# Band placement of the attention probabilities shared between the scalar and vector engines, with a new semaphore

A Trainium2 kernel in raw Bass, reviewed for correctness before it was run.

## The reference

~~~python
import numpy as np
import jax
import jax.numpy as jnp
def _softmax(x, axis=-1):
    return jax.nn.softmax(x, axis=axis)
def _gelu(x):
    return jax.nn.gelu(x, approximate=True)
def _silu(x):
    return jax.nn.silu(x)
def _sigmoid(x):
    return jax.nn.sigmoid(x)
def _layernorm(x, axis=-1, eps=1e-05):
    m = jnp.mean(x, axis=axis, keepdims=True)
    v = jnp.var(x, axis=axis, keepdims=True)
    return (x - m) / jnp.sqrt(v + eps)
def _scatter_add(tgt, idx, src, axis=0):
    return tgt.at[idx].add(src)
def _segment_sum(src, seg, n):
    return jax.ops.segment_sum(src, seg, n)
kernel_name = 'mk_macaron_d1_jaxref_r8_24dc01'
def setup_inputs(seed: int=0):
    np.random.seed(seed)
    _w = jnp.asarray
    def _L0_attn_setup():
        import jax, jax.numpy as jnp
        import numpy as np
        B, S, D_IN = (4, 256, 128)
        D_Q = D_K = D_V = 128
        key = jax.random.key(seed)
        ks = jax.random.split(key, 6)
        s = lambda d: 1.0 / np.sqrt(d)
        return {'x': jax.random.normal(ks[0], (B, S, D_IN), dtype=jnp.float32), 'Wk': jax.random.normal(ks[1], (D_K, D_IN), dtype=jnp.float32) * s(D_IN), 'Wq': jax.random.normal(ks[2], (D_Q, D_IN), dtype=jnp.float32) * s(D_IN), 'Wv': jax.random.normal(ks[3], (D_V, D_IN), dtype=jnp.float32) * s(D_IN), 'Wa': jax.random.normal(ks[4], (D_Q, D_K), dtype=jnp.float32) * s(D_K), 'Wb': jax.random.normal(ks[5], (D_V, D_V), dtype=jnp.float32) * s(D_V)}
    _L0_attn_in = _L0_attn_setup()
    def _L0_ffn_setup():
        import jax, jax.numpy as jnp
        import numpy as np
        DIM = 128
        DEPTH = 6
        HEADS = 16
        DIM_HEAD = 64
        WINDOW = 32
        INNER = HEADS * DIM_HEAD
        DIM_INNER = int(DIM * 4 * 2 / 3)
        QK_SCALE = 8.0
        def shift_tokens(t):
            a, s = jnp.split(t, 2, -1)
            s = jnp.pad(s, ((0, 0), (1, 0), (0, 0)))[:, :-1]
            return jnp.concatenate([a, s], -1)
        def l2norm(t):
            return t / jnp.maximum(jnp.linalg.norm(t, axis=-1, keepdims=True), 1e-12)
        def rotate_half(x):
            x1, x2 = jnp.split(x, 2, -1)
            return jnp.concatenate([-x2, x1], -1)
        def rotary_tables(n):
            half = jnp.arange(0, DIM_HEAD, 2, dtype=jnp.float32)
            inv_freq = 1.0 / 10000.0 ** (half / DIM_HEAD)
            t = jnp.arange(n, dtype=jnp.float32)
            freqs = t[:, None] * inv_freq[None, :]
            freqs = jnp.concatenate([freqs, freqs], -1)
            base_scale = (half + 0.4 * DIM_HEAD) / (1.4 * DIM_HEAD)
            power = (t - n // 2) / (WINDOW // 2)
            scale = base_scale[None, :] ** power[:, None]
            scale = jnp.concatenate([scale, scale], -1)
            return (freqs, scale)
        def local_attention(q, k, v):
            b, h, n, d = q.shape
            w = WINDOW
            nw = n // w
            bq = q.reshape(b, h, nw, w, d)
            bk = k.reshape(b, h, nw, w, d)
            bv = v.reshape(b, h, nw, w, d)
            def look(t):
                p = jnp.pad(t, ((0, 0), (0, 0), (1, 0), (0, 0), (0, 0)))
                return jnp.concatenate([p[:, :, :nw], p[:, :, 1:]], axis=3)
            bk2, bv2 = (look(bk), look(bv))
            seq = jnp.arange(n).reshape(nw, w)
            seq_p = jnp.pad(seq, ((1, 0), (0, 0)), constant_values=-1)
            jt = jnp.concatenate([seq_p[:nw], seq_p[1:]], axis=1)
            it = seq[:, :, None]
            jb = jt[:, None, :]
            mask = (it < jb) | (it > jb + w) | (jb == -1)
            sim = jnp.einsum('bhwie,bhwje->bhwij', bq, bk2) * QK_SCALE
            sim = jnp.where(mask, -jnp.finfo(sim.dtype).max, sim)
            attn = jax.nn.softmax(sim, -1)
            out = jnp.einsum('bhwij,bhwje->bhwie', attn, bv2)
            return out.reshape(b, h, n, d)
        def attn_layer(x, Wqkv, qs, ksc, Wo):
            b, n, _ = x.shape
            qkv = x @ Wqkv
            q, k, v = jnp.split(qkv, 3, -1)
            sh = lambda t: t.reshape(b, n, HEADS, DIM_HEAD).transpose(0, 2, 1, 3)
            q, k, v = (sh(q), sh(k), sh(v))
            q = l2norm(q) * qs
            k = l2norm(k) * ksc
            freqs, scale = rotary_tables(n)
            cos, sin = (jnp.cos(freqs), jnp.sin(freqs))
            q = q * cos * scale + rotate_half(q) * sin * scale
            inv = 1.0 / scale
            k = k * cos * inv + rotate_half(k) * sin * inv
            out = local_attention(q, k, v)
            out = out.transpose(0, 2, 1, 3).reshape(b, n, INNER)
            return out @ Wo
        def ffn_layer(x, g, bln, W1, b1, W2, b2):
            mu = x.mean(-1, keepdims=True)
            var = ((x - mu) ** 2).mean(-1, keepdims=True)
            xn = (x - mu) / jnp.sqrt(var + 1e-05) * g + bln
            hg = xn @ W1 + b1
            a, gate = jnp.split(hg, 2, -1)
            return a * jax.nn.gelu(gate, approximate=False) @ W2 + b2
        key = jax.random.key(seed)
        ks = jax.random.split(key, 8)
        B, N = (2, 256)
        init = lambda k, shape: jax.random.normal(k, shape, jnp.float32) * 0.02
        return {'x': jax.random.normal(ks[0], (B, N, DIM), jnp.float32), 'Wqkv': init(ks[1], (DEPTH, DIM, 3 * INNER)), 'q_scale': jnp.ones((DEPTH, DIM_HEAD), jnp.float32), 'k_scale': jnp.ones((DEPTH, DIM_HEAD), jnp.float32), 'Wo': init(ks[2], (DEPTH, INNER, DIM)), 'ln_g': jnp.ones((DEPTH, DIM), jnp.float32), 'ln_b': jnp.zeros((DEPTH, DIM), jnp.float32), 'W1': init(ks[3], (DEPTH, DIM, 2 * DIM_INNER)), 'b1': jnp.zeros((DEPTH, 2 * DIM_INNER), jnp.float32), 'W2': init(ks[4], (DEPTH, DIM_INNER, DIM)), 'b2': jnp.zeros((DEPTH, DIM), jnp.float32)}
    _L0_ffn_in = _L0_ffn_setup()
    _d = {'L0_attn_x': _L0_attn_in['x'], 'L0_attn_Wk': _L0_attn_in['Wk'], 'L0_attn_Wq': _L0_attn_in['Wq'], 'L0_attn_Wv': _L0_attn_in['Wv'], 'L0_attn_Wa': _L0_attn_in['Wa'], 'L0_attn_Wb': _L0_attn_in['Wb'], 'L0_ffn_Wqkv': _L0_ffn_in['Wqkv'], 'L0_ffn_q_scale': _L0_ffn_in['q_scale'], 'L0_ffn_k_scale': _L0_ffn_in['k_scale'], 'L0_ffn_Wo': _L0_ffn_in['Wo'], 'L0_ffn_ln_g': _L0_ffn_in['ln_g'], 'L0_ffn_ln_b': _L0_ffn_in['ln_b'], 'L0_ffn_W1': _L0_ffn_in['W1'], 'L0_ffn_b1': _L0_ffn_in['b1'], 'L0_ffn_W2': _L0_ffn_in['W2'], 'L0_ffn_b2': _L0_ffn_in['b2']}
    _x0 = _d['L0_attn_x']
    _d['L0_attn_x'] = jax.random.normal(jax.random.fold_in(jax.random.key(seed), 1), (4, 512, 128), dtype=_x0.dtype)
    del _x0
    return _d
def reference(L0_attn_x, L0_attn_Wk, L0_attn_Wq, L0_attn_Wv, L0_attn_Wa, L0_attn_Wb, L0_ffn_Wqkv, L0_ffn_q_scale, L0_ffn_k_scale, L0_ffn_Wo, L0_ffn_ln_g, L0_ffn_ln_b, L0_ffn_W1, L0_ffn_b1, L0_ffn_W2, L0_ffn_b2):
    def _L0_attn_ref(x, Wk, Wq, Wv, Wa, Wb):
        import jax, jax.numpy as jnp
        import numpy as np
        B, S, D_IN = (4, 256, 128)
        D_Q = D_K = D_V = 128
        k = jnp.einsum('bsd,kd->bsk', x, Wk)
        q = jnp.einsum('bsd,qd->bsq', x, Wq)
        v = jnp.einsum('bsd,vd->bsv', x, Wv)
        ak = jnp.einsum('bsk,qk->bsq', k, Wa)
        e = jnp.einsum('biq,bjq->bij', q, ak)
        alpha = jax.nn.softmax(e, axis=-1)
        u = jnp.einsum('bsv,wv->bsw', v, Wb)
        out = jnp.einsum('bij,bjv->biv', alpha, u)
        return out
    def _L0_ffn_ref(x, Wqkv, q_scale, k_scale, Wo, ln_g, ln_b, W1, b1, W2, b2):
        import jax, jax.numpy as jnp
        import numpy as np
        DIM = 128
        DEPTH = 6
        HEADS = 16
        DIM_HEAD = 64
        WINDOW = 32
        INNER = HEADS * DIM_HEAD
        DIM_INNER = int(DIM * 4 * 2 / 3)
        QK_SCALE = 8.0
        def shift_tokens(t):
            a, s = jnp.split(t, 2, -1)
            s = jnp.pad(s, ((0, 0), (1, 0), (0, 0)))[:, :-1]
            return jnp.concatenate([a, s], -1)
        def l2norm(t):
            return t / jnp.maximum(jnp.linalg.norm(t, axis=-1, keepdims=True), 1e-12)
        def rotate_half(x):
            x1, x2 = jnp.split(x, 2, -1)
            return jnp.concatenate([-x2, x1], -1)
        def rotary_tables(n):
            half = jnp.arange(0, DIM_HEAD, 2, dtype=jnp.float32)
            inv_freq = 1.0 / 10000.0 ** (half / DIM_HEAD)
            t = jnp.arange(n, dtype=jnp.float32)
            freqs = t[:, None] * inv_freq[None, :]
            freqs = jnp.concatenate([freqs, freqs], -1)
            base_scale = (half + 0.4 * DIM_HEAD) / (1.4 * DIM_HEAD)
            power = (t - n // 2) / (WINDOW // 2)
            scale = base_scale[None, :] ** power[:, None]
            scale = jnp.concatenate([scale, scale], -1)
            return (freqs, scale)
        def local_attention(q, k, v):
            b, h, n, d = q.shape
            w = WINDOW
            nw = n // w
            bq = q.reshape(b, h, nw, w, d)
            bk = k.reshape(b, h, nw, w, d)
            bv = v.reshape(b, h, nw, w, d)
            def look(t):
                p = jnp.pad(t, ((0, 0), (0, 0), (1, 0), (0, 0), (0, 0)))
                return jnp.concatenate([p[:, :, :nw], p[:, :, 1:]], axis=3)
            bk2, bv2 = (look(bk), look(bv))
            seq = jnp.arange(n).reshape(nw, w)
            seq_p = jnp.pad(seq, ((1, 0), (0, 0)), constant_values=-1)
            jt = jnp.concatenate([seq_p[:nw], seq_p[1:]], axis=1)
            it = seq[:, :, None]
            jb = jt[:, None, :]
            mask = (it < jb) | (it > jb + w) | (jb == -1)
            sim = jnp.einsum('bhwie,bhwje->bhwij', bq, bk2) * QK_SCALE
            sim = jnp.where(mask, -jnp.finfo(sim.dtype).max, sim)
            attn = jax.nn.softmax(sim, -1)
            out = jnp.einsum('bhwij,bhwje->bhwie', attn, bv2)
            return out.reshape(b, h, n, d)
        def attn_layer(x, Wqkv, qs, ksc, Wo):
            b, n, _ = x.shape
            qkv = x @ Wqkv
            q, k, v = jnp.split(qkv, 3, -1)
            sh = lambda t: t.reshape(b, n, HEADS, DIM_HEAD).transpose(0, 2, 1, 3)
            q, k, v = (sh(q), sh(k), sh(v))
            q = l2norm(q) * qs
            k = l2norm(k) * ksc
            freqs, scale = rotary_tables(n)
            cos, sin = (jnp.cos(freqs), jnp.sin(freqs))
            q = q * cos * scale + rotate_half(q) * sin * scale
            inv = 1.0 / scale
            k = k * cos * inv + rotate_half(k) * sin * inv
            out = local_attention(q, k, v)
            out = out.transpose(0, 2, 1, 3).reshape(b, n, INNER)
            return out @ Wo
        def ffn_layer(x, g, bln, W1, b1, W2, b2):
            mu = x.mean(-1, keepdims=True)
            var = ((x - mu) ** 2).mean(-1, keepdims=True)
            xn = (x - mu) / jnp.sqrt(var + 1e-05) * g + bln
            hg = xn @ W1 + b1
            a, gate = jnp.split(hg, 2, -1)
            return a * jax.nn.gelu(gate, approximate=False) @ W2 + b2
        for i in range(DEPTH):
            x = attn_layer(shift_tokens(x), Wqkv[i], q_scale[i], k_scale[i], Wo[i]) + x
            x = ffn_layer(shift_tokens(x), ln_g[i], ln_b[i], W1[i], b1[i], W2[i], b2[i]) + x
        return x
    x = L0_attn_x
    x = x + 0.5 * _L0_ffn_ref(_layernorm(x, axis=-1), L0_ffn_Wqkv, L0_ffn_q_scale, L0_ffn_k_scale, L0_ffn_Wo, L0_ffn_ln_g, L0_ffn_ln_b, L0_ffn_W1, L0_ffn_b1, L0_ffn_W2, L0_ffn_b2)
    x = x + _L0_attn_ref(_layernorm(x, axis=-1), L0_attn_Wk, L0_attn_Wq, L0_attn_Wv, L0_attn_Wa, L0_attn_Wb)
    x = x + 0.5 * _L0_ffn_ref(_layernorm(x, axis=-1), L0_ffn_Wqkv, L0_ffn_q_scale, L0_ffn_k_scale, L0_ffn_Wo, L0_ffn_ln_g, L0_ffn_ln_b, L0_ffn_W1, L0_ffn_b1, L0_ffn_W2, L0_ffn_b2)
    return x
_drawn_inputs = setup_inputs
def setup_inputs(seed=0):
    import zlib
    import numpy as np
    out = dict(_drawn_inputs(seed))
    spreads = {'L0_ffn_q_scale': (1.0, 0.6),
     'L0_ffn_k_scale': (1.0, 0.6),
     'L0_ffn_ln_g': (1.0, 0.6),
     'L0_ffn_ln_b': (0.0, 0.8),
     'L0_ffn_b1': (0.0, 0.527),
     'L0_ffn_b2': (0.0, 0.1)}
    factors = {}
    for name, (base, spread) in spreads.items():
        noise = np.random.default_rng([zlib.crc32(name.encode()), seed]).standard_normal(out[name].shape)
        drawn = base * np.exp(spread * noise) if base else spread * noise
        out[name] = jnp.asarray(drawn.astype(out[name].dtype))
    for name, factor in factors.items():
        out[name] = (out[name] * factor).astype(out[name].dtype)
    return out
~~~

## The kernel before

This version passed the check below.

Parts that the change does not touch are left out, as marked.

~~~python
from contextlib import ExitStack
import concourse.bass as bass
from concourse import mybir
F32 = mybir.dt.float32
F32R = mybir.dt.float32r
BF16 = mybir.dt.bfloat16
ALU = mybir.AluOpType
ACT = mybir.ActivationFunctionType
AX_X = mybir.AxisListType.X
P = 128
B, S, D = 4, 512, 128
LAYERS, HEADS, DH, WIN = 6, 16, 64, 32
HALF = DH // 2
GH = P // HALF
GROUPS = HEADS // GH
TILES = S // P
WPT = P // WIN
PAIRS = HEADS // 2
V_COLS = GH * DH
V_CHUNKS = (2, 2, 4, 0)
FF = D * 4 * 2 // 3
CHUNKS = [(c, min(P, FF - c)) for c in range(0, FF, P)]
NC = len(CHUNKS)
ITERS = LAYERS * B
SPAN = P + WIN
QK_SCALE = 8.0
LN_EPS = 1e-5
NORM_EPS = 1e-12
MASKED = -1e30
VEC = 6 + 2 * NC + 1
def need(eng, sem, count):
    if not isinstance(count, int) or count > 0:
        eng.wait_ge(sem, count)
def macaron(nc, x_t, w_qk, w_v, w_o, w_1, w_2, vec, rot, mask, ident, a_w, sel, spread_sel, out):
    with ExitStack() as ctx:
        def sb(name, shape, dt=F32):
            return ctx.enter_context(nc.sbuf_tensor(name, shape, dt))
        def ps(name, shape):
            return ctx.enter_context(nc.psum_tensor(name, shape, F32))
        def sem(name):
            return ctx.enter_context(nc.semaphore(name))
        X = sb("X", [P, B, S])
        Z = sb("Z", [P, B, S])
        wqk = sb("wqk", [P, GROUPS, 4, P])
        wv = sb("wv", [P, HEADS * DH])
        wo = sb("wo", [P, PAIRS, D])
        w1 = sb("w1", [P, 2 * FF])
        w2 = sb("w2", [P, NC, D])
        attn_w = sb("attn_w", [P, 5, D])
        vecs = sb("vecs", [P, LAYERS, VEC])
        vqk = sb("vqk", [P, 4])
        vff = sb("vff", [P, VEC - 4])
        rotary = sb("rotary", [P, 4, S])
        cq, sq_, ck, sk = (rotary[:, i, :] for i in range(4))
        identity = sb("identity", [P, P])
        identity16 = sb("identity16", [P, P], BF16)
        mask16 = sb("mask16", [P, 2, 2 * GH * 2 * WIN], BF16)
        head_sel = sb("head_sel", [P, WIN])
        mean_w = sb("mean_w", [P, P])
        xs = sb("xs", [P, S])
        squares = sb("squares", [P, 4, S])
        sumsq = sb("sumsq", [P, 2, S])
        q_terms = sb("q_terms", [P, 4, S])
# ... lines 64 to 76 left out
        ln_split = sb("ln_split", [P, TILES, WIN], F32R)
        ln_rows = sb("ln_rows", [P, TILES * WIN], F32R)
        row_sel = sb("row_sel", [P, WPT, P], F32R)
        row_max = sb("row_max", [P, TILES * GH])
        row_sum = sb("row_sum", [P, TILES * GH])
        inv_sum = sb("inv_sum", [P, TILES * GH])
        probs = sb("probs", [P, TILES * GH, 2 * WIN])
        probs_t = sb("probs_t", [P, TILES, GH, 2, WIN])
        band = sb("band", [P, TILES, GH, SPAN])
        V = sb("V", [P, TILES, HEADS * DH])
        heads_out = sb("heads_out", [P, PAIRS, S])
        z_mid = sb("z_mid", [P, S])
        z_shift = sb("z_shift", [P, S])
        centred = sb("centred", [P, S])
        ln_sq = sb("ln_sq", [P, S])
        ln_var = sb("ln_var", [P, TILES])
        ln_inv = sb("ln_inv", [P, TILES])
        ln_rstd = sb("ln_rstd", [P, TILES])
        ln_out = sb("ln_out", [P, S])
        ln_aff = sb("ln_aff", [P, S])
        gate = sb("gate", [P, NC, S])
        hidden = sb("hidden", [P, NC, S])
        primer = sb("primer", [P, 3])
        p4 = ps("p4", [P, 4, S])
        pq, pk = p4[:, 0:2, :], p4[:, 2:4, :]
        pS = ps("pS", [P, 2, S])
        pO = ps("pO", [P, S])
        pM = ps("pM", [P, S])
        V_BANK = (pO, pM, pO, pM)
        O_BANK = ((pO, pM), (pO, pM), (pM, pO), (pM, pO))
        K_BANK = (pO, pO, pO, pM)
        consts_in, consts_cast, cleared = sem("consts_in"), sem("consts_cast"), sem("cleared")
        wqk_in = [sem(f"wqk_in{g}") for g in range(GROUPS)]
        wv_in, wo_in, wff_in = sem("wv_in"), sem("wo_in"), sem("wff_in")
        xs_ready = sem("xs_ready")
        q_proj, k_proj, squared, paired = sem("q_proj"), sem("k_proj"), sem("squared"), sem("paired")
        q_prod, k_prod, q_rot, k_rot = sem("q_prod"), sem("k_prod"), sem("q_rot"), sem("k_rot")
        summed, by_token, clamped, inverted, rooted = (
            sem("summed"), sem("by_token"), sem("clamped"), sem("inverted"), sem("rooted"))
        k_low, k_rowed, rstd_low, rstd_rowed = sem("k_low"), sem("k_rowed"), sem("rstd_low"), sem("rstd_rowed")
        k_turned, rstd_turned, n_turned = sem("k_turned"), sem("rstd_turned"), sem("n_turned")
        spread_k, k_norm, khat_in = sem("spread_k"), sem("k_norm"), sem("khat_in")
        scored, maxed, shifted, scaled, expd = (sem("scored"), sem("maxed"), sem("shifted"), sem("scaled"), sem("expd"))
        rows_summed, sums_inverted, normed = sem("rows_summed"), sem("sums_inverted"), sem("normed")
        transposed, placed, valued, o_saved = sem("transposed"), sem("placed"), sem("valued"), sem("o_saved")
        v_proj, v_saved = sem("v_proj"), sem("v_saved")
        vqk_set, vff_set = sem("vqk_set"), sem("vff_set")
        o_proj, z_mid_set, z_shifted = sem("o_proj"), sem("z_mid_set"), sem("z_shifted")
        mean_done, centred_set, ln_squared, var_done = (sem("mean_done"), sem("centred_set"), sem("ln_squared"), sem("var_done"))
        var_eps, var_inverted, rstd_set, rstd_spread = (sem("var_eps"), sem("var_inverted"), sem("rstd_set"), sem("rstd_spread"))
        ln_scaled, ln_done = sem("ln_scaled"), sem("ln_done")
        gates_up, values_up, gelu_done, hidden_set = (sem("gates_up"), sem("values_up"), sem("gelu_done"), sem("hidden_set"))
        ff_down, z_done = sem("ff_down"), sem("z_done")
        n_mean, n_centred, n_squared, n_var, n_eps, n_inv, n_rstd, n_low, n_rowed, n_spread, n_done = (
            sem("n_" + s) for s in ("mean", "centred", "squared", "var", "eps", "inv", "rstd", "low", "rowed", "spread", "done"))
        x_updated = sem("x_updated")
        a_kqv, a_k, a_v, a_q, a_ak, a_u, a_aks, a_us, a_scores, a_max, a_exp = (
            sem("a_" + s) for s in ("kqv", "k", "v", "q", "ak", "u", "aks", "us", "scores", "max", "exp"))
        a_sum, a_isum, a_norm, a_tr, a_trs, a_trd, a_out, a_done = (
            sem("a_" + s) for s in ("sum", "isum", "norm", "tr", "trs", "trd", "out", "done"))
        out_stored = sem("out_stored")
        block = ctx.enter_context(nc.Block())
        CONSTS = 8 * 16
        def has(g, back, prev, cur):
            return cur if g >= back else prev
        def batch(t, n):
            return t[:, bass.ds(n % B, 1), :].rearrange("p a s -> p (a s)")
        def emit(body, eng, n0):
            body(n0, prev=False, cur=True)
            with eng.Fori(n0 + 1, n0 + ITERS) as n:
                body(n, prev=True, cur=True)
            body(n0 + ITERS, prev=True, cur=False)
        @block.sync
        def _(sp):
            for dst, src in ((X[:], x_t), (vecs[:], vec), (rotary[:], rot), (identity[:], ident),
                             (squares[:, 0:2, :], mask), (head_sel[:], sel), (squares[:, 2, :], spread_sel),
                             (attn_w[:].rearrange("p a m -> p (a m)"), a_w)):
                sp.dma_start(dst, src).then_inc(consts_in, 16)
            def load_qk(layer, g):
                sp.dma_start(wqk[:, g, :, :].rearrange("p a m -> p (a m)"),
                             w_qk[bass.ds(layer, 1), g, :, :].rearrange("a p m -> p (a m)")).then_inc(wqk_in[g], 16)
            def load_v(layer):
                sp.dma_start(wv[:], w_v[bass.ds(layer, 1), :, :].rearrange("a p m -> p (a m)")).then_inc(wv_in, 16)
            def load_o(layer):
                sp.dma_start(wo[:].rearrange("p a m -> p (a m)"),
                             w_o[bass.ds(layer, 1), :, :].rearrange("a p m -> p (a m)")).then_inc(wo_in, 16)
            def load_ff(layer):
                sp.dma_start(w1[:], w_1[bass.ds(layer, 1), :, :].rearrange("a p m -> p (a m)")).then_inc(wff_in, 16)
                sp.dma_start(w2[:].rearrange("p a m -> p (a m)"),
# ... lines 166 to 197 left out
        def _(pe):
# ... lines 199 to 201 left out
            pe.wait_ge(cleared, 7)
            def spread(rows, bank=pM):
                by_window = bank[:].rearrange("p (j q t) -> p j q t", j=TILES, q=WPT)
                for q in range(WPT):
                    last = mm(by_window[:, :, q, :], row_sel[:, q, :], rows[:], start=True, stop=True)
                return last
            def layer_norm(k, src):
# ... lines 209 to 246 left out
            def body(n, prev, cur, st):
                for g in range(GROUPS):
# ... lines 249 to 259 left out
                    def values(pair):
                        bank = O_BANK[g][pair]
                        for hh in range(2):
                            h = 2 * pair + hh
                            feat = (GH * ((g - 3) % GROUPS) + h) * DH
                            for j in range(TILES):
                                wide = min(SPAN, S - P * j)
                                last = mm(bank[DH * hh:DH * (hh + 1), P * j:P * j + wide],
                                          V[:, j, feat:feat + DH], band[:, j, h, 0:wide],
                                          start=(j == 0), stop=(j == TILES - 1), skip_group_check=True)
                        last.then_inc(valued, 1)
                    def scores(half):
                        qr = q_rotated[:, (g - 1) % 2, :, :]
                        mm(pS[:, half, :], identity16[:], mask16[:, half, :], start=True, stop=False,
                           skip_group_check=True)
                        for j in range(2):
                            cols = j * GH * 2 * WIN
                            for ab in range(2):
                                for q in range(WPT):
                                    w = WPT * (2 * half + j) + q
                                    last = mm(pS[WIN * q:WIN * (q + 1), half, cols:cols + GH * 2 * WIN],
                                              qr[:, ab, WIN * w:WIN * (w + 1)],
# ... lines 282 to 284 left out
                    def spread_keys():
                        need(pe, k_rowed, u + 1)
                        need(pe, o_saved, 2 * u - 5)
                        spread(k_rows, K_BANK[g]).then_inc(spread_k, 1)
                    def lengths():
                        need(pe, paired, 2 * u + 2)
                        need(pe, v_saved, 2 * u + 2)
                        for qk in range(2):
                            by_window = sumsq[:, qk, :].rearrange("p (j q t) -> p j q t", j=TILES, q=WPT)
                            for q in range(WPT):
                                last = mm(pM[WIN * q:WIN * (q + 1), P * qk:P * (qk + 1)], head_sel[:],
                                          by_window[:, :, q, :], start=True, stop=True, skip_group_check=True)
                        last.then_inc(summed, 1)
                    if cur:
                        need(pe, xs_ready, n + 1 + st)
                        need(pe, wqk_in[g], 16 * (n // B + 1))
                        need(pe, k_prod, u)
                        project(pk, 2, k_proj)
                    if cur:
                        need(pe, q_prod, u)
                        if g == 0 and prev:
                            need(pe, z_done, n)
                        project(pq, 0, q_proj)
                    if g < 3 and cur:
                        need(pe, wv_in, 16 * (n // B + 1))
                        need(pe, k_norm, u)
                        need(pe, o_saved, 2 * u - 6)
                        project_v(0)
                        project_v(1)
                    if g == 3 and prev:
                        need(pe, ln_squared, n)
                        need(pe, v_saved, 8 * n + 8 if cur else 8 * n)
                        for j in range(TILES):
                            last = mm(pO[:, j:j + 1], ln_sq[:, P * j:P * (j + 1)], mean_w[:, 0:1], start=True, stop=True)
                        last.then_inc(var_done, 1)
                    if has(g, 1, prev, cur):
                        need(pe, shifted, u - 1)
                        need(pe, q_rot, u)
                        need(pe, khat_in, 16 * GH * u)
                        scores(0)
                    if g < 3 and cur:
                        lengths()
                    if has(g, 1, prev, cur):
                        scores(1).then_inc(scored, 1)
                    if g == 3 and cur:
                        lengths()
                    if g == 3 and prev:
                        need(pe, rstd_rowed, n)
                        spread(ln_rows, pO).then_inc(rstd_spread, 1)
                    if has(g, 3, prev, cur):
                        need(pe, placed, u - 2)
                        need(pe, v_saved, 2 * u + 2 if cur else 8 * n)
                        if cur:
                            need(pe, by_token, u + 1)
                        else:
                            need(pe, k_norm, 4 * n)
                        values(0)
                        if g == 3 and prev:
                            need(pe, ln_scaled, n)
                        values(1)
                    if g == 2 and prev:
                        need(pe, wo_in, 16 * ((n - 1) // B + 1))
                        need(pe, o_saved, 8 * n - 1)
                        for i in range(PAIRS // 2):
                            mm(pM[:], wo[:, i, :], heads_out[:, i, :], start=(i == 0), stop=False)
                        need(pe, o_saved, 8 * n)
                    if cur and not (g == 3 and prev):
                        spread_keys()
                    if g == 2 and prev:
                        for i in range(PAIRS // 2, PAIRS):
                            last = mm(pM[:], wo[:, i, :], heads_out[:, i, :], start=False, stop=(i == PAIRS - 1))
                        last.then_inc(o_proj, 1)
                    if g == 2 and cur:
                        need(pe, k_norm, u + 1)
                        project_v(2)
                        if prev:
                            need(pe, z_mid_set, n)
                        project_v(3)
                    if g == 2 and prev:
                        need(pe, z_shifted, n)
                        if cur:
                            need(pe, v_saved, 2 * u + 3)
                        mm(pO[:], mean_w[:], z_shift[:], start=True, stop=True).then_inc(mean_done, 1)
                    if g == 3 and prev:
                        need(pe, ln_done, n)
                        need(pe, wff_in, 32 * ((n - 1) // B + 1))
                        for c, bank in enumerate((pq[:, 0, :], pq[:, 1, :], pk[:, 0, :])):
                            if cur:
                                need(pe, q_prod if c < 2 else k_prod, u + 1)
                            f, m = CHUNKS[c]
                            mm(bank[0:m, :], w1[:, FF + f:FF + f + m], ln_aff[:], start=True, stop=True)\
                                .then_inc(gates_up, 1)
                        if cur:
                            spread_keys()
                        need(pe, o_saved, 2 * (u - 3) + 2 if cur else 8 * n)
                        for c, bank in enumerate((pk[:, 1, :], pO[:], pM[:])):
                            if c == 2 and cur:
# ... lines 382 to 398 left out
            pe.wait_ge(a_done, B + 1)
            with pe.Fori(0, B) as b:
                layer_norm(2 * B + b, batch(X, b))
            emit(lambda n, prev, cur: body(n, prev, cur, 1), pe, ITERS)
        @block.scalar
        def _(act):
            run = nc.scalar.activation
            act.wait_ge(cleared, 7)
            def root_rstd():
                run(ln_split[:, :, 0:GH], ln_inv[:].unsqueeze(2).to_broadcast([P, TILES, GH]), ACT.Sqrt)
                return run(ln_rstd[:], ln_inv[:], ACT.Sqrt)
            def layer_norm(k):
                need(act, n_centred, k + 1)
                run(ln_sq[:], centred[:], ACT.Square).then_inc(n_squared, 1)
                need(act, n_inv, k + 1)
                root_rstd().then_inc(n_rstd, 1)
            def attention(b):
                need(act, a_kqv, b + 1)
                run(squares[:, 0, :], p4[:, 0, :], ACT.Copy).then_inc(a_k, 1)
                run(squares[:, 2, :], p4[:, 2, :], ACT.Copy).then_inc(a_v, 1)
                need(act, a_ak, b + 1)
                run(squares[:, 3, :], p4[:, 3, :], ACT.Copy).then_inc(a_aks, 1)
                need(act, a_max, b + 1)
                for i in range(TILES):
                    last = run(q_terms[:, i, :], p4[:, i, :], ACT.Exp, bias=row_max[:, i:i + 1])
                last.then_inc(a_exp, 1)
                need(act, a_tr, b + 1)
                run(k_terms[:, 0:2, :], p4[:, 0:2, :], ACT.Copy).then_inc(a_trs, 1)
            def shift_in(n, n_ready):
                need(act, z_done, n_ready + 1)
                run(xs[0:D // 2, :], batch(Z, n)[0:D // 2, :], ACT.Copy)
                run(xs[D // 2:D, 1:S], batch(Z, n)[D // 2:D, 0:S - 1], ACT.Copy).then_inc(xs_ready, 1)
            def body(n, prev, cur):
                for g in range(GROUPS):
                    u = 4 * n + g
                    g3 = (g - 3) % GROUPS
                    def save_values(pair):
                        need(act, valued, 2 * (u - 3) + pair + 1)
                        run(heads_out[:, 2 * g3 + pair, :], O_BANK[g][pair][:], ACT.Copy).then_inc(o_saved, 1)
                    def save_v(c):
                        j, heads = 2 * (c % 2), V_COLS * (g + c // 2)
                        need(act, v_proj, 2 * u + c + 1)
                        run(V[:, j:j + 2, heads:heads + V_COLS], V_BANK[c][:].rearrange("p (j f) -> p j f", j=2),
                            ACT.Copy).then_inc(v_saved, 1)
                    def place(unit):
                        need(act, transposed, unit + 1)
                        need(act, valued, 2 * unit)
                        for q in range(WPT):
                            rows = slice(WIN * q, WIN * (q + 1))
                            run(band[rows, :, :, WIN * q:WIN * (q + 1)], probs_t[rows, :, :, 1, :], ACT.Copy)
                        for q in range(1, WPT):
                            rows = slice(WIN * q, WIN * (q + 1))
                            run(band[WIN * (q - 1):WIN * q, :, :, WIN * q:WIN * (q + 1)],
                                probs_t[rows, :, :, 0, :], ACT.Copy)
                        run(band[P - WIN:P, 0:TILES - 1, :, P:SPAN], probs_t[0:WIN, 1:TILES, :, 0, :], ACT.Copy)\
                            .then_inc(placed, 1)
                    if cur:
                        need(act, k_proj, u + 1)
                        need(act, paired, 2 * u - 1)
                        run(squares[:, 0:2, :], pk, ACT.Square).then_inc(squared, 1)
                    if cur:
                        need(act, q_proj, u + 1)
                        need(act, paired, 2 * u)
                        run(squares[:, 2:4, :], pq, ACT.Square).then_inc(squared, 1)
                    if has(g, 2, prev, cur):
                        need(act, scaled, u - 1)
                        run(probs[:], probs[:], ACT.Exp, scale=QK_SCALE).then_inc(expd, 1)
                    if g < 3 and cur:
                        need(act, valued, 2 * u - 6)
                        save_v(0)
                        save_v(1)
                    if g == 3 and prev:
                        need(act, var_inverted, n)
                        root_rstd().then_inc(rstd_set, 1)
                    if g in (1, 2) and has(g, 3, prev, cur):
                        place(u - 3)
                    if cur:
                        need(act, inverted, u + 1)
                        need(act, scaled, u - 1)
                        need(act, k_rowed, u)
                        keys = inv2[:, TILES * GH:].rearrange("p (j h) -> p j h", h=GH)
                        run(k_split[:, :, 0:GH], keys, ACT.Sqrt)
                        run(inv_k[:], keys, ACT.Sqrt)
                        run(inv_q[:, g % 2, :], inv2[:, 0:TILES * GH], ACT.Sqrt).then_inc(rooted, 1)
                    if g == 3 and prev:
                        need(act, ln_scaled, n)
                        need(act, z_done, n)
                        run(ln_aff[:], ln_out[:], ACT.Identity, bias=vff[:, 1:2]).then_inc(ln_done, 1)
                    if has(g, 3, prev, cur):
                        if g == 3:
                            need(act, o_proj, n)
                        save_values(0)
                        save_values(1)
                    if g == 2 and cur:
                        place(u - 2)
                        save_v(2)
                        save_v(3)
                    if g == 2 and prev:
                        need(act, centred_set, n)
                        run(ln_sq[:], centred[:], ACT.Square).then_inc(ln_squared, 1)
                    if g == 3 and prev:
                        for c, bank in enumerate((pq[:, 0, :], pq[:, 1, :], pk[:, 0, :])):
                            m = CHUNKS[c][1]
                            need(act, gates_up, NC * (n - 1) + c + 1)
                            run(gate[0:m, c, :], bank[0:m, :], ACT.Gelu, bias=vff[0:m, 3 + NC + c:4 + NC + c])\
                                .then_inc(gelu_done, 1)
                    if g == 3 and cur:
                        need(act, v_proj, 2 * u + 2)
                        shift_in(n + 1, n - 1)
                        place(u - 2)
            with act.Fori(0, B) as b:
                layer_norm(b)
            act.wait_ge(n_done, B + 1)
            shift_in(0, 0)
            emit(body, act, 0)
            with act.Fori(0, B) as b:
                layer_norm(B + b)
            with act.Fori(0, B) as b:
                attention(b)
            with act.Fori(0, B) as b:
# ... lines 519 to 523 left out
        def _(dve):
            v = nc.vector
            v.memset(khat[:], 0.0).then_inc(cleared, 1)
            v.memset(band[:], 0.0).then_inc(cleared, 1)
            v.memset(xs[:], 0.0).then_inc(cleared, 1)
            v.memset(z_shift[:], 0.0).then_inc(cleared, 1)
# ... lines 530 to 538 left out
            dve.wait_ge(cleared, 7)
            def rows_of(split, value, rows, low, turned_, count):
                v.tensor_tensor(split[:, :, GH:2 * GH], value, split[:, :, 0:GH].bitcast(F32), ALU.subtract)\
                    .then_inc(low, 1)
                need(dve, low, count)
                v.transpose(turned[:], split[:].bitcast(F32).rearrange("p j r -> p (j r)")).then_inc(turned_, 1)
                need(dve, turned_, count)
                return v.tensor_copy(rows[:], turned[:])
            def layer_norm(k, src, dst):
                need(dve, n_mean, k + 1)
                need(dve, n_done, k + 1)
                v.tensor_tensor(centred[:], src, pM[:], ALU.subtract).then_inc(n_centred, 1)
                need(dve, n_var, k + 1)
                v.tensor_scalar(ln_var[:], pM[:, 0:TILES], LN_EPS, None, ALU.add).then_inc(n_eps, 1)
                need(dve, n_eps, k + 1)
                v.reciprocal(ln_inv[:], ln_var[:]).then_inc(n_inv, 1)
                need(dve, n_rstd, k + 1)
                rows_of(ln_split, ln_rstd[:].unsqueeze(2).to_broadcast([P, TILES, GH]), ln_rows, n_low, n_turned, k + 1)\
                    .then_inc(n_rowed, 1)
                need(dve, n_spread, k + 1)
                v.tensor_tensor(dst, centred[:], pM[:], ALU.mult).then_inc(n_done, 1)
            def attention(b):
                need(dve, a_kqv, b + 1)
                v.tensor_copy(squares[:, 1, :], p4[:, 1, :]).then_inc(a_q, 1)
                need(dve, a_u, b + 1)
                v.tensor_copy(sumsq[:, 0, :], pO[:]).then_inc(a_us, 1)
                need(dve, a_scores, b + 1)
                v.tensor_reduce(row_max[:, 0:TILES], p4[:], AX_X, ALU.max, negate=True).then_inc(a_max, 1)
                need(dve, a_exp, b + 1)
                v.reduce_sum(row_sum[:, 0:TILES], q_terms[:], AX_X).then_inc(a_sum, 1)
                need(dve, a_sum, b + 1)
                v.reciprocal(inv_sum[:, 0:TILES], row_sum[:, 0:TILES]).then_inc(a_isum, 1)
                need(dve, a_isum, b + 1)
                v.tensor_tensor(q_terms[:], q_terms[:], inv_sum[:, 0:TILES].unsqueeze(2).to_broadcast([P, TILES, S]),
                                ALU.mult).then_inc(a_norm, 1)
                need(dve, a_tr, b + 1)
                v.tensor_copy(k_terms[:, 2:4, :], p4[:, 2:4, :]).then_inc(a_trd, 1)
                need(dve, a_out, b + 1)
                v.tensor_tensor(batch(X, b), batch(X, b), pS[:, 0, :], ALU.add).then_inc(a_done, 1)
            def body(n, prev, cur, st):
                if cur:
                    need(dve, k_prod, 4 * n)
                    layer = n // B - LAYERS * st
                    v.tensor_copy(vqk[:], vecs[:, bass.ds(layer, 1), 0:4].rearrange("p a c -> p (a c)"))\
                        .then_inc(vqk_set, 1)
                    need(dve, vqk_set, n + 1)
                for g in range(GROUPS):
                    u = 4 * n + g
                    def transpose_probs():
                        need(dve, normed, u - 1)
                        need(dve, placed, u - 2)
                        v.transpose(probs_t[:].rearrange("p j h b t -> p (j h b t)"),
                                    probs[:].rearrange("p r s -> p (r s)")).then_inc(transposed, 1)
                    def rows_of_keys():
                        need(dve, rooted, u + 1)
                        need(dve, spread_k, u)
                        rows_of(k_split, inv_k[:], k_rows, k_low, k_turned, u + 1).then_inc(k_rowed, 1)
                    def terms(dst, src, vcol, cos, sin, which=(0, 1, 2, 3)):
                        for i in which:
                            half, table = ((0, cos), (1, sin), (1, cos), (0, sin))[i]
                            last = v.scalar_tensor_tensor(out=dst[:, i, :], in0=src[:, half, :],
                                                          scalar=vqk[:, vcol + half:vcol + half + 1], in1=table,
                                                          op0=ALU.mult, op1=ALU.mult)
                        return last
                    if cur:
                        need(dve, squared, 2 * u + 1)
                        need(dve, k_rot, u)
                        terms(k_terms, pk, 2, ck, sk).then_inc(k_prod, 1)
                    if g == 3 and prev:
                        need(dve, var_done, n)
                        v.tensor_scalar(ln_var[:], pO[:, 0:TILES], LN_EPS, None, ALU.add).then_inc(var_eps, 1)
                        need(dve, var_eps, n)
                        v.reciprocal(ln_inv[:], ln_var[:]).then_inc(var_inverted, 1)
                    if cur:
                        need(dve, squared, 2 * u + 2)
                        need(dve, q_rot, u)
                        terms(q_terms, pq, 0, cq, sq_, (0, 1))
                    if g == 3 and prev:
                        need(dve, rstd_set, n)
                        rows_of(ln_split, ln_rstd[:].unsqueeze(2).to_broadcast([P, TILES, GH]), ln_rows, rstd_low,
                                rstd_turned, n).then_inc(rstd_rowed, 1)
                    if has(g, 2, prev, cur):
                        need(dve, expd, u - 1)
                        v.reduce_sum(row_sum[:], probs[:], AX_X).then_inc(rows_summed, 1)
                        need(dve, rows_summed, u - 1)
                        v.reciprocal(inv_sum[:], row_sum[:]).then_inc(sums_inverted, 1)
                    if cur:
                        need(dve, summed, u + 1)
                        need(dve, clamped, u)
                        v.transpose(tok_sums[:].rearrange("p a b -> p (a b)"), pM[:, 0:2 * P]).then_inc(by_token, 1)
                        need(dve, by_token, u + 1)
                        need(dve, inverted, u)
                        v.tensor_scalar(norm2[:].rearrange("p (a h) -> p a h", h=GH), tok_sums[:, :, 0:GH],
                                        NORM_EPS ** 2, None, ALU.max).then_inc(clamped, 1)
                        need(dve, clamped, u + 1)
                        need(dve, rooted, u)
                        v.reciprocal(inv2[:], norm2[:]).then_inc(inverted, 1)
                    if g == 3 and prev:
                        need(dve, rstd_spread, n)
                        v.scalar_tensor_tensor(out=ln_out[:], in0=centred[:], scalar=vff[:, 0:1], in1=pO[:],
                                               op0=ALU.mult, op1=ALU.mult).then_inc(ln_scaled, 1)
                    if cur:
                        terms(q_terms, pq, 0, cq, sq_, (2, 3)).then_inc(q_prod, 1)
                    if g in (0, 3) and cur:
                        rows_of_keys()
                    if has(g, 1, prev, cur):
                        need(dve, scored, u)
                        scores = pS[:].rearrange("p b (r s) -> p (b r) s", s=2 * WIN)
                        v.reduce_max(row_max[:], scores, AX_X).then_inc(maxed, 1)
                    if g in (1, 2) and cur:
                        rows_of_keys()
                    if g > 0 and has(g, 2, prev, cur):
                        transpose_probs()
                    if cur:
                        need(dve, spread_k, u + 1)
                        need(dve, k_rot, u + 1)
                        need(dve, khat_in, 16 * GH * u)
                        v.tensor_tensor(k_normed[:], k_rotated[:], K_BANK[g][:].unsqueeze(1).to_broadcast([P, 2, S]),
                                        ALU.mult).then_inc(k_norm, 1)
                    if g == 0 and prev:
                        transpose_probs()
                    if has(g, 1, prev, cur):
                        need(dve, maxed, u)
                        need(dve, transposed, u - 1)
                        v.tensor_tensor(probs[:], scores, row_max[:].unsqueeze(2).to_broadcast([P, TILES * GH, 2 * WIN]),
                                        ALU.subtract).then_inc(shifted, 1)
                    if g == 2 and prev:
                        need(dve, z_done, n)
                        layer = (n - 1) // B - LAYERS * st
                        v.tensor_copy(vff[:], vecs[:, bass.ds(layer, 1), 4:].rearrange("p a c -> p (a c)"))\
                            .then_inc(vff_set, 1)
# ... lines 670 to 710 left out
        def _(pool):
            tt = nc.gpsimd.tensor_tensor
            def body(n, prev, cur):
                for g in range(GROUPS):
                    u = 4 * n + g
                    if has(g, 2, prev, cur):
                        need(pool, shifted, u - 1)
                        need(pool, rooted, u - 1)
                        tt(probs[:], probs[:], inv_q[:, g % 2, :].unsqueeze(2).to_broadcast([P, TILES * GH, 2 * WIN]),
                           ALU.mult).then_inc(scaled, 1)
                    if cur:
                        for i, qk in enumerate((1, 0)):
                            need(pool, squared, 2 * u + i + 1)
                            need(pool, summed, u)
                            tt(sumsq[:, qk, :], squares[:, 2 * i, :], squares[:, 2 * i + 1, :], ALU.add)\
                                .then_inc(paired, 1)
                    if has(g, 2, prev, cur):
                        need(pool, sums_inverted, u - 1)
                        tt(probs[:], probs[:], inv_sum[:].unsqueeze(2).to_broadcast([P, TILES * GH, 2 * WIN]), ALU.mult)\
# ... lines 730 to 743 left out
def kernel(**inputs):
# ... lines 745 to 751 left out
    for c, name in ((0, "q_scale"), (2, "k_scale")):
        halves = f(name).reshape(LAYERS, 2, HALF).transpose(2, 0, 1)
        vec[:, :, c:c + 2] = np.tile(halves, (GH, 1, 1))
# ... lines 755 to 769 left out
    rot = np.tile(rot, (GH, 1, 1))
# ... lines 771 to 777 left out
    spread_sel = (row < 2 * GH) & (row % GH == np.arange(P)[None, :] // HALF)
    spread_sel = np.stack([spread_sel & (np.arange(P)[:, None] // WIN == q) for q in range(WPT)], 1)
    arrays = {
        "x_t": a["L0_attn_x"].transpose(2, 0, 1),
# ... lines 782 to 791 left out
        "sel": sel,
        "spread_sel": spread_sel.reshape(P, WPT * P).astype(np.float32),
    }
    arrays = {k: np.ascontiguousarray(x) for k, x in arrays.items()}
    nc = bacc.Bacc("TRN2", target_bir_lowering=False, num_devices=1)
    args = {k: nc.dram_tensor(k + "_dram", x.shape, F32, kind="ExternalInput").ap() for k, x in arrays.items()}
    out = nc.dram_tensor("out_dram", (P, B, S), F32, kind="ExternalOutput").ap()
# ... lines 799 to 802 left out
~~~

## The change

In groups 1 and 2 the scalar engine copied all the transposed probability blocks into `band` itself, on the path to the value matmuls. The change gives the first `PLACED_BY_VECTOR = 3` diagonal blocks of each such placement to the vector engine, so the two engines fill disjoint parts of `band` side by side. A new semaphore `placed_too` counts the vector engine's share. The tensor engine waits on it before it reads `band`, and the vector engine waits on it before it overwrites `probs_t`.

~~~diff
--- before.py
+++ after.py
@@ -15,8 +15,9 @@
 GROUPS = HEADS // GH
 TILES = S // P
 WPT = P // WIN
 PAIRS = HEADS // 2
+PLACED_BY_VECTOR = 3
 V_COLS = GH * DH
 V_CHUNKS = (2, 2, 4, 0)
 FF = D * 4 * 2 // 3
 CHUNKS = [(c, min(P, FF - c)) for c in range(0, FF, P)]
@@ -117,9 +118,9 @@
         k_turned, rstd_turned, n_turned = sem("k_turned"), sem("rstd_turned"), sem("n_turned")
         spread_k, k_norm, khat_in = sem("spread_k"), sem("k_norm"), sem("khat_in")
         scored, maxed, shifted, scaled, expd = (sem("scored"), sem("maxed"), sem("shifted"), sem("scaled"), sem("expd"))
         rows_summed, sums_inverted, normed = sem("rows_summed"), sem("sums_inverted"), sem("normed")
-        transposed, placed, valued, o_saved = sem("transposed"), sem("placed"), sem("valued"), sem("o_saved")
+        transposed, placed, placed_too, valued, o_saved = sem("transposed"), sem("placed"), sem("placed_too"), sem("valued"), sem("o_saved")
         v_proj, v_saved = sem("v_proj"), sem("v_saved")
         vqk_set, vff_set = sem("vqk_set"), sem("vff_set")
         o_proj, z_mid_set, z_shifted = sem("o_proj"), sem("z_mid_set"), sem("z_shifted")
         mean_done, centred_set, ln_squared, var_done = (sem("mean_done"), sem("centred_set"), sem("ln_squared"), sem("var_done"))
@@ -332,8 +333,10 @@
                         need(pe, rstd_rowed, n)
                         spread(ln_rows, pO).then_inc(rstd_spread, 1)
                     if has(g, 3, prev, cur):
                         need(pe, placed, u - 2)
+                        if g in (1, 2):
+                            need(pe, placed_too, 2 * (n - 1 - st) + g)
                         need(pe, v_saved, 2 * u + 2 if cur else 8 * n)
                         if cur:
                             need(pe, by_token, u + 1)
                         else:
@@ -439,12 +442,12 @@
                         j, heads = 2 * (c % 2), V_COLS * (g + c // 2)
                         need(act, v_proj, 2 * u + c + 1)
                         run(V[:, j:j + 2, heads:heads + V_COLS], V_BANK[c][:].rearrange("p (j f) -> p j f", j=2),
                             ACT.Copy).then_inc(v_saved, 1)
-                    def place(unit):
+                    def place(unit, by_vector=0):
                         need(act, transposed, unit + 1)
                         need(act, valued, 2 * unit)
-                        for q in range(WPT):
+                        for q in range(by_vector, WPT):
                             rows = slice(WIN * q, WIN * (q + 1))
                             run(band[rows, :, :, WIN * q:WIN * (q + 1)], probs_t[rows, :, :, 1, :], ACT.Copy)
                         for q in range(1, WPT):
                             rows = slice(WIN * q, WIN * (q + 1))
@@ -470,9 +473,9 @@
                     if g == 3 and prev:
                         need(act, var_inverted, n)
                         root_rstd().then_inc(rstd_set, 1)
                     if g in (1, 2) and has(g, 3, prev, cur):
-                        place(u - 3)
+                        place(u - 3, PLACED_BY_VECTOR)
                     if cur:
                         need(act, inverted, u + 1)
                         need(act, scaled, u - 1)
                         need(act, k_rowed, u)
@@ -586,8 +589,10 @@
                     u = 4 * n + g
                     def transpose_probs():
                         need(dve, normed, u - 1)
                         need(dve, placed, u - 2)
+                        if g in (1, 2) and has(g, 3, prev, cur):
+                            need(dve, placed_too, 2 * (n - 1 - st) + g)
                         v.transpose(probs_t[:].rearrange("p j h b t -> p (j h b t)"),
                                     probs[:].rearrange("p r s -> p (r s)")).then_inc(transposed, 1)
                     def rows_of_keys():
                         need(dve, rooted, u + 1)
@@ -616,8 +621,15 @@
                     if g == 3 and prev:
                         need(dve, rstd_set, n)
                         rows_of(ln_split, ln_rstd[:].unsqueeze(2).to_broadcast([P, TILES, GH]), ln_rows, rstd_low,
                                 rstd_turned, n).then_inc(rstd_rowed, 1)
+                    if g in (1, 2) and has(g, 3, prev, cur):
+                        need(dve, transposed, u - 2)
+                        need(dve, valued, 2 * (u - 3))
+                        for q in range(PLACED_BY_VECTOR):
+                            rows = slice(WIN * q, WIN * (q + 1))
+                            last = v.tensor_copy(band[rows, :, :, WIN * q:WIN * (q + 1)], probs_t[rows, :, :, 1, :])
+                        last.then_inc(placed_too, 1)
                     if has(g, 2, prev, cur):
                         need(dve, expd, u - 1)
                         v.reduce_sum(row_sum[:], probs[:], AX_X).then_inc(rows_summed, 1)
                         need(dve, rows_summed, u - 1)
~~~

## The check

The check is the build for the chip, then a run in the instruction-level simulator with its race detector on. The run must end, and the outputs must be finite and agree with the reference within bounds. The ways it can end:

A. it passes
B. a data race: two accesses to the same memory (SBUF, PSUM or DRAM) that nothing orders, a PSUM bank conflict among them
C. a semaphore race: a wait that different increments can meet, or an increment or clear that is not ordered with a wait and can change what the wait sees
D. deadlock or hang: instructions wait on each other for ever, whether the build finds the cycle, the simulator stops, or the run times out
E. NaN or inf turns up in an output or on the way
F. wrong values: finite, but they differ from the reference by more than the check allows
G. a read of memory that was never written or still holds another tile's data, or an access out of bounds
H. the build refuses the kernel: no space, an operand or instruction that the hardware rules do not allow, or a check of the builder such as low-precision accumulation
I. the chip stops the program with an error

## The review, before the run

**Count of `placed_too`.** The vector engine increments once per body for g = 1 and g = 2, when `has(g, 3, prev, cur)` holds. For g < 3 that is simply `prev`.

`emit(..., 0)` runs prev bodies at n = 1..24 (loop 1..23, then the tail n = 24). `emit(..., ITERS)` runs them at n = 25..48. Body n = 24 appears twice, but only once with `prev`, so prev bodies are numbered 1..48 without a gap. After the increment at (n, g) the value is 2(n-1)+g in both stages.

The waits ask for `2 * (n - 1 - st) + g`. With st = 0 that is exact: n = 24, g = 2 gives 48. With st = 1 it is two short. At n = 25, g = 1 the wait is 47, the semaphore already holds 48, and the needed value is 49. In the whole second stage this wait therefore admits the tensor engine one body early.

**Does something else order DVE write and PE read of `band`?**
- Loop bodies (`cur` true): PE also has `need(pe, by_token, u + 1)`. The `by_token` transpose follows the new copies in the DVE stream. The kernel already relies on a later increment covering earlier work of the same engine (`last.then_inc`). These trips are ordered despite the weak wait.
- Tail body n = 48 (`cur` false): the branch is `need(pe, k_norm, 4 * n)`, which only covers DVE work from before this body.
 - At g = 1, u = 193, the PE waits are placed ≥ 191, placed_too ≥ 93, v_saved ≥ 384 and k_norm ≥ 192.
 - `placed_too` is already 94 from n = 47, and the needed value is 95.
 - `placed` comes from ACT, whose `place(u - 3, PLACED_BY_VECTOR)` waits only on `transposed` and `valued`, after an Exp gated by `scaled`. Those lead back to DVE work of g = 0 (transposed, shifted), never to the DVE copies of g = 1.
 - So `values(0)` reads `band` rows 0..95 in the diagonal blocks with nothing ordering it after `v.tensor_copy(band[rows, ...])`.
- At n = 48, g = 2 the wait is 94 against a needed 96, with the same hole.
- The stage 1 tail, n = 24, has the exact count and is safe.

In time the three DVE copies probably finish before ACT's Exp and five copies, so values may well come out right. A detector that goes by semaphore order should still object.

**`probs_t` rewritten by DVE.** The same short count guards `transpose_probs()`. Between the copies and the transpose, DVE waits on its own later `rows_summed` at `u - 1`, so the copies' reads are done. At n = 48, g = 2 no transpose follows. Safe.

**`band` write after read.** DVE waits `valued` ≥ 2(u-3), as ACT's `place` does. Safe.

**`band` write against write.** ACT keeps diagonal q = 3, the off-diagonals (rows 32(q-1), columns 32q) and the spill columns. DVE writes rows 32q, columns 32q for q = 0..2. The bytes are disjoint. ACT's later full `place(u - 2)` needs `valued` and a newer `transposed`, which DVE raises after its copies. In stage 2 at n = 24 it needs valued ≥ 192, behind the exact stage 1 wait. Safe.

**RAW on `probs_t`.** `need(dve, transposed, u - 2)` names the unit being placed (u-3). Safe.

**Deadlock.** DVE at g waits for PE values of the previous group. With `cur`, those precede `spread_keys`, on which DVE has already waited through `spread_k`. In the tail, PE g = 0 needs nothing DVE issues later. No cycle, and no wait exceeds its final count.

**Operands.** Each copy has one SBUF input, fp32, start partitions 0/32/64, shape [32, 4, 4, 32] on both sides. `band` was cleared, so there is no uninitialised read. PSUM banks are untouched. Numerics are unchanged because these are plain copies.

**Least trusted place:** `need(pe, placed_too, 2 * (n - 1 - st) + g)` in the last body of the second stage.

Chances: A 12%, B 78%, C 3%, D 2%, E 0.5%, F 3%, G 0.5%, H 0.5%, I 0.5%.

Forecast: B.

## The result

The version failed with a data race.

~~~text
RaceCondition: Single-core race (core 0)
READ(band) without proper synchronization with prior op WRITE(band) which is DVE instruction #5003, but this READ is only synchronized with DVE instructions through #5002.
Prior Instruction I-4369 : DVE TensorCopy wait:S[valued]>=380 out=[dt.float32@band_set:[[2560, 32], [160, 16], [1, 32]]] in=[dt.float32@probs_t_set+32:[[1024, 32], [64, 16], [1, 32]]] 
Current Instruction I-2245 :  PE Matmult wait:S[k_norm]>=192 out=[dt.float32@pO_set:[[512, 64], [1, 160]]] in=[dt.float32@band_set:[[2560, 128], [1, 160]], dt.float32@V_set+512:[[4096, 128], [1, 64]]] start_tensor_calc=True stop_tensor_calc=False tile_size=(128, 64) tile_position=(0, 0) 
~~~

## The repair

A later version passed the same check. Against the failing version:

~~~diff
--- before.py
+++ after.py
@@ -329,19 +329,19 @@
                         scores(1).then_inc(scored, 1)
                     if g == 3 and cur:
                         lengths()
                     if g == 3 and prev:
                         need(pe, rstd_rowed, n)
                         spread(ln_rows, pO).then_inc(rstd_spread, 1)
                     if has(g, 3, prev, cur):
                         need(pe, placed, u - 2)
                         if g in (1, 2):
-                            need(pe, placed_too, 2 * (n - 1 - st) + g)
+                            need(pe, placed_too, 2 * (n - 1) + g)
                         need(pe, v_saved, 2 * u + 2 if cur else 8 * n)
                         if cur:
                             need(pe, by_token, u + 1)
                         else:
                             need(pe, k_norm, 4 * n)
                         values(0)
                         if g == 3 and prev:
                             need(pe, ln_scaled, n)
                         values(1)
@@ -585,19 +585,19 @@
                     v.tensor_copy(vqk[:], vecs[:, bass.ds(layer, 1), 0:4].rearrange("p a c -> p (a c)"))\
                         .then_inc(vqk_set, 1)
                     need(dve, vqk_set, n + 1)
                 for g in range(GROUPS):
                     u = 4 * n + g
                     def transpose_probs():
                         need(dve, normed, u - 1)
                         need(dve, placed, u - 2)
                         if g in (1, 2) and has(g, 3, prev, cur):
-                            need(dve, placed_too, 2 * (n - 1 - st) + g)
+                            need(dve, placed_too, 2 * (n - 1) + g)
                         v.transpose(probs_t[:].rearrange("p j h b t -> p (j h b t)"),
                                     probs[:].rearrange("p r s -> p (r s)")).then_inc(transposed, 1)
                     def rows_of_keys():
                         need(dve, rooted, u + 1)
                         need(dve, spread_k, u)
                         rows_of(k_split, inv_k[:], k_rows, k_low, k_turned, u + 1).then_inc(k_rowed, 1)
                     def terms(dst, src, vcol, cos, sin, which=(0, 1, 2, 3)):
                         for i in which:
                             half, table = ((0, cos), (1, sin), (1, cos), (0, sin))[i]
~~~

## Which parts matter

Each of these was run through the same check:

- only the part of the repair at lines 338 to 338 (from `need(pe, placed_too, 2 * (n - 1 - st) + g)`) of the failing version: passed the check
- only the part of the repair at lines 594 to 594 (from `need(dve, placed_too, 2 * (n - 1 - st) + g)`) of the failing version: failed with a data race, as before

## Why

The fault is one of arithmetic in a semaphore wait on the tensor engine: `need(pe, placed_too, 2 * (n - 1 - st) + g)`. In the second stage (`st` = 1) it asks for two increments too few.

The vector engine raises `placed_too` once at g = 1 and once at g = 2 of every body with `prev`. Those bodies are n = 1..24 in the first stage and n = 25..48 in the second. Body 24 is emitted twice, but only once with `prev`. After the copies at (n, g) the semaphore therefore holds 2(n - 1) + g in both stages, and subtracting `st` has no basis in the count.

The message can be placed from its wait values.
- The matmul waits for `k_norm` ≥ 192. `4 * n` = 192 gives n = 48, the tail body, where `cur` is false.
- The copy waits for `valued` ≥ 380. `2 * (u - 3)` = 380 gives u = 193, which is n = 48, g = 1.
- The source `probs_t_set+32` and the destination at the start of `band` make it the q = 0 copy.
- The matmul reads `V_set+512`. At g = 1, h = 0 the code gives `feat` = 4 * 2 * 64 = 512, so it is the first matmul of `values(0)`.

At that point the tensor engine asks for `placed_too` ≥ 2(48 - 1 - 1) + 1 = 93. Body 47 has already left it at 94, so the wait holds nothing back. The copies of this group bring it to 95, and that is the value needed.

In bodies with `cur` the wait `need(pe, by_token, u + 1)` hides the error, because that transpose follows the copies in the vector stream. In its place the tail has `k_norm`, which covers only earlier vector work.

`placed` comes from the scalar engine. By the code, its chain leads through `scaled` to the `shifted` subtraction of g = 0, before the copies. That fits "only synchronized with DVE instructions through #5002", one short of the copy.

The repair drops `- st` in two places, and the runs of parts decide between them. Line 338, the tensor engine's wait, passed alone. Line 594, the vector engine's wait, failed alone with a data race, as before.

Line 338 is a cure and does not merely silence the check. The wait becomes 95 at g = 1 and 96 at g = 2, the exact counts after the last copy of each group. Since `last.then_inc(placed_too, 1)` sits on the third copy of one engine's in-order stream, it covers all three.

Line 594 has nothing to do with this race. It corrects the same miscount, but the copies' reads of `probs_t` are already behind the later `rows_summed` wait before the transpose.

The tool reported one pair only. By count the wait at n = 48, g = 2 had the same hole (94 asked, 96 needed), but no run shows it reported. The outputs of the failing version are not shown either.

## On a chip

It could do harm on a chip: by the Trainium skill, "Trainium Architecture — The Big Picture", engines run in parallel and are ordered only by semaphores, so the matmul could read diagonal blocks of `band` that still hold an earlier unit's probabilities and give wrong finite values in the last body. Whether the timing would ever allow it is not shown: no chip run is given, and the scalar engine's exponential and its own copies delay the tensor engine meanwhile.

## The review in hindsight

The review was right in both letter and place. The deciding step was to count the `prev` bodies as 1..48 without a gap, which made `2 * (n - 1 - st) + g` two short in the second stage.

It then asked what else ordered the read. `need(pe, by_token, u + 1)` covers every body with `cur`, and the tail has `need(pe, k_norm, 4 * n)` in its place. Its place, n = 48, g = 1 with `k_norm` ≥ 192, agrees with the message, and its counts of `placed_too` (93 asked, 94 already there, 95 needed) follow from the code.

It also closed the second use of the short count, in `transpose_probs()`, by the `rows_summed` wait. The run with only line 338 repaired agrees with that. Its remark that the copies probably finish in time is marked as a guess, and no run shown tests it. No real flaw is found.

## What to carry to other kernels

When a semaphore is added to a loop emitted in several stages, count its increments over every prologue, loop and tail body and compare them with each wait in each stage. A stage correction such as `- st` needs a missing or extra increment to justify it. A wait that is too low can be hidden in the steady loop by another wait, so work out the tail bodies on their own, where those other waits change or drop out.
